# A change to a kernel

A Trainium2 kernel in raw Bass for eight cores. Each change is traced through the code before it is run; then its result is given, and at the end why.

## The inputs

From the reference program:

~~~python
kernel_name = 'mk_seq_preln_d1_jaxref_r4_5c32e5'
_drawn_inputs = setup_inputs
def setup_inputs(seed: int=0):
    np.random.seed(seed)
    _w = jnp.asarray
    def _L0_attn_setup():
        import jax, jax.numpy as jnp
        import numpy as np
        B, T, D, C = (4, 2048, 256, 64)
        key = jax.random.key(seed)
        k1, k2, k3 = jax.random.split(key, 3)
        out = jax.random.normal(k1, (B, T, D), jnp.float32)
        W_write = jax.random.normal(k2, (D, D), jnp.float32) / np.float32(np.sqrt(D))
        W_read = jax.random.normal(k3, (D, D), jnp.float32) / np.float32(np.sqrt(D))
        decay = jnp.float32(4.6)
        log_alpha = jnp.log(jnp.float32(0.03))
        return {'out': out, 'W_write': W_write, 'W_read': W_read, 'decay': decay, 'log_alpha': log_alpha}
    _L0_attn_in = _L0_attn_setup()
    def _L0_ffn_setup():
        import jax, jax.numpy as jnp
        import numpy as np
        HID = 256
        INTER = 1024
        RDIM = 128
        HEADS = 4
        NUM_EXPERTS = 4096
        NUM_KEYS = 128
        TOPK = 8
        B, T = (2, 512)
        key = jax.random.key(seed)
        ks = jax.random.split(key, 8)
        s = lambda fan_in: 1.0 / np.sqrt(fan_in)
        return {'hidden_states': jax.random.normal(ks[0], (B, T, HID), jnp.float32), 'Wq': jax.random.normal(ks[1], (HEADS * RDIM, HID), jnp.float32) * s(HID), 'keys': jax.random.normal(ks[2], (HEADS, NUM_KEYS, 2, RDIM // 2), jnp.float32) * s(RDIM // 2), 'down_embed': jax.random.normal(ks[3], (NUM_EXPERTS, HID), jnp.float32) * 0.02, 'up_embed': jax.random.normal(ks[4], (NUM_EXPERTS, HID), jnp.float32) * 0.02, 'Wg': jax.random.normal(ks[5], (INTER, HID), jnp.float32) * s(HID), 'Wu': jax.random.normal(ks[6], (INTER, HID), jnp.float32) * s(HID), 'Wd': jax.random.normal(ks[7], (HID, INTER), jnp.float32) * s(INTER)}
    _L0_ffn_in = _L0_ffn_setup()
    _d = {'L0_attn_out': _L0_attn_in['out'], 'L0_attn_W_write': _L0_attn_in['W_write'], 'L0_attn_W_read': _L0_attn_in['W_read'], 'L0_attn_decay': _L0_attn_in['decay'], 'L0_attn_log_alpha': _L0_attn_in['log_alpha'], 'L0_ffn_Wq': _L0_ffn_in['Wq'], 'L0_ffn_keys': _L0_ffn_in['keys'], 'L0_ffn_down_embed': _L0_ffn_in['down_embed'], 'L0_ffn_up_embed': _L0_ffn_in['up_embed'], 'L0_ffn_Wg': _L0_ffn_in['Wg'], 'L0_ffn_Wu': _L0_ffn_in['Wu'], 'L0_ffn_Wd': _L0_ffn_in['Wd']}
    _x0 = _d['L0_attn_out']
    _d['L0_attn_out'] = jax.random.normal(jax.random.fold_in(jax.random.key(seed), 1), (8, 512, 256), dtype=_x0.dtype)
    del _x0
    return _d
def setup_inputs(seed=0):
    import zlib
    import numpy as np
    out = dict(_drawn_inputs(seed))
    spreads = {}
    factors = {'L0_ffn_Wq': 8.0, 'L0_ffn_keys': 8.0, 'L0_ffn_down_embed': 8.0, 'L0_ffn_up_embed': 8.0}
    for name, (base, spread) in spreads.items():
        noise = np.random.default_rng([zlib.crc32(name.encode()), seed]).standard_normal(out[name].shape)
        drawn = base * np.exp(spread * noise) if base else spread * noise
        out[name] = jnp.asarray(drawn.astype(out[name].dtype))
    for name, factor in factors.items():
        out[name] = (out[name] * factor).astype(out[name].dtype)
    return out
~~~

## The kernel

This version passes the check below. Parts that the changes do not touch are left out, as marked.

~~~python
from contextlib import ExitStack
import concourse.bass as bass
from concourse import mybir
ALU = mybir.AluOpType
ACT = mybir.ActivationFunctionType
F32, F16, BF16, I32, U32 = mybir.dt.float32, mybir.dt.float16, mybir.dt.bfloat16, mybir.dt.int32, mybir.dt.uint32
AX_X = mybir.AxisListType.X
NCORES = 8
P = 128
T, D = 512, 256
NQ = T // P
KC = D // P
INTER = 1024
NIC = INTER // P
HEADS, NK, TOPK, HALF = 4, 128, 8, 64
PICKS = HEADS * TOPK
NE = 4096
NI = NE // P
EPS = 1e-5
X_SCALE = 2.0 ** 10
W_SCALE = 2.0 ** 14
P_SCALE = 2.0 ** 12
HALVES = ((0, 0), (0, 1), (1, 0))
EXPONENT = 0x7F800000
PIECE = 1024
NPIECE = 2 * KC * NE // PIECE
NDOWN = NPIECE // 2
BLOCKS = NI // NDOWN
NCHUNK = 4
CHUNK = P // NCHUNK
BUILD = CHUNK // 2
QUARTER = CHUNK // 4
NQUARTER = P // QUARTER
def dense_kernel(nc, x, wwrite, wreadT, scalars, wq, keys, down, up, wg, wu, wd,
                 ident_d, diffs_d, causal_d, iota_d, rank_d, umask_d, out):
    ctx = ExitStack()
    with ctx:
        def sbuf(name, cols, dt=F32):
            return ctx.enter_context(nc.sbuf_tensor(name, [P, cols], dt))
        sems = {}
        def sem(name):
            if name not in sems:
                sems[name] = ctx.enter_context(nc.semaphore(name))
            return sems[name]
        class Region:
            def __init__(self, whole, start=0):
                self.whole, self.at = whole, start
            def take(self, n, dt=F32):
                words = n if dt in (F32, I32, U32) else n // 2
                v = self.whole[:, self.at:self.at + words]
                self.at += words
                assert self.at <= self.whole.shape[1], self.at
                return v if dt == F32 else v.bitcast(dt)
# ... lines 54 to 56 left out
        def down_w(s, k, i):
            at = k * BLOCKS * P + (i % BLOCKS) * P
            return parts[:, i // BLOCKS, s, at:at + P]
        def up_w(s, i):
            at = (i % BLOCKS) * D
            return parts[:, NDOWN + i // BLOCKS, s, at:at + D]
# ... lines 63 to 67 left out
        att = [a.take(T - P * s) for s in range(NQ)]
        decay_tab = a.take(T)
        wc = a.take(KC * D).rearrange("p (k d) -> p k d", k=KC)
        x2n = a.take(NQ * D).rearrange("p (q d) -> p q d", q=NQ)
# ... lines 72 to 77 left out
        BLOCKS_RAW = s.at // T
        e = Region(zone, s.at)
        wq_sb = e.take(8 * D)[0:HALF].rearrange("p (g d) -> p g d", g=8)
        keys_sb = e.take(8 * NK)[0:HALF].rearrange("p (g k) -> p g k", g=8)
        ww_sb = e.take(KC * D).rearrange("p (k d) -> p k d", k=KC)
        wr_sb = e.take(KC * D).rearrange("p (k d) -> p k d", k=KC)
        diffs = e.take(T)
# ... lines 85 to 99 left out
        def a_rows(n, part, g):
            at = (part * BUILD + g) * NI
            return a_sb[:, n, :, at:at + NI]
# ... lines 103 to 106 left out
        xperm = s.take(NCHUNK * D).rearrange("p (c d) -> p c d", c=NCHUNK)
        P_LATE = s.at
        p_late = [s.take(NI // 2 * QUARTER * NQ).rearrange("p (i t) -> p i t", i=NI // 2) for _ in range(4)]
        NSCALED = 3
        VECTOR_SCALED = 8
        scaled_sb = sbuf("scaled", NSCALED * PIECE)
        scaled = scaled_sb[:, :].rearrange("p (n c) -> p n c", c=PIECE)
        squared = [scaled[:, n].bitcast(BF16) for n in (0, 1, 0, 2, 2, 2)]
        squared += [late[:, P_LATE + n * PIECE:P_LATE + (n + 1) * PIECE].bitcast(BF16) for n in (0, 1, 0)]
        small = sbuf("small", 6000)
        s = Region(small)
        x2s = s.take(2 * KC * T, F16).rearrange("p (s k t) -> p s k t", s=2, k=KC)
        x1 = s.take(NQ * D).rearrange("p (q d) -> p q d", q=NQ)
        p_late += [x1[:, 2 * n:2 * n + 2].rearrange("p q d -> p (q d)").rearrange("p (i t) -> p i t", i=NI // 2) for n in range(2)]
        top = s.take(2 * NQ * HEADS * TOPK).rearrange("p (g q h k) -> p g q h k", g=2, q=NQ, h=HEADS)
        topi = s.take(2 * NQ * HEADS * TOPK, U32).rearrange("p (g q h k) -> p g q h k", g=2, q=NQ, h=HEADS)
        comb = s.take(HEADS * 64).rearrange("p (h a b) -> p h a b", h=HEADS, a=TOPK)
        best = s.take(NQ * PICKS).rearrange("p (q h k) -> p q h k", q=NQ, h=HEADS)
        besti = s.take(NQ * PICKS, U32)
        rank_of = [s.take(NQ * PICKS, U32) for _ in range(2)]
        pick = [v.bitcast(F32) for v in rank_of]
        topf = s.take(2 * NQ * HEADS * TOPK).rearrange("p (g c r) -> p g c r", g=2, r=8)
        past = s.take(NQ * PICKS)
        esub = s.take(NQ * PICKS)
        esum = s.take(NQ * HEADS)
        table = s.take(3 * NQ * PICKS).rearrange("p (n c) -> p n c", n=3)
        tab16 = s.take(4 * P, F16).rearrange("p (n t) -> p n t", n=4)
        hit_i = s.take(BUILD * NI, F16).rearrange("p (g i) -> p g i", g=BUILD)
        hit_p = s.take(2 * BUILD * NI, F16).rearrange("p (s g i) -> p s g i", s=2, g=BUILD)
        stats = s.take(NQ * 6).rearrange("p (q n) -> p q n", q=NQ)
        mv = s.take(NQ * 2).rearrange("p (q n) -> p q n", q=NQ)
        half_var, std, r0, r1, step, shift = (s.take(NQ) for _ in range(6))
        ident = s.take(P)
        iota = s.take(P, F16)
        rank = s.take(TOPK)
        umask = s.take(NQ)
        scal = s.take(96)
        warm = s.take(P + 512, F16)
        psum = ctx.enter_context(nc.psum_tensor("psum", [P, 8 * 512], F32))
        def bank(n, count=1):
            return psum[:, 512 * n:512 * (n + count)]
        PAIR = (0, 4, 6, 2)
        SCORE_BANK = (4, 5, 0, 1)
        FOLD_BANK = (6, 7, 0, 1)
        WARM_UP = 11
        ACT_FROM, ACT_MASKS = 5, 2
        UP_BANK = (2, 3)
        DOWN_BANK = 6
        TABLE_BANK = 4
        def col(n, k=1):
            return scal[:, n:n + k]
        KF, WG, WU, WD_, DN0, DN, UP, WQ, KEY = range(9)
        mx, mxr, pw, rp, ws = (10 * n for n in range(5))
        SIM_OUT, GATE_IN, H_SCALE, MLP_OUT, Z_IN0, Z_IN, PROB, EXP_OUT = range(50, 58)
        DEC, LA, NEG, POS, NAB, EXPN, LNN, LOGG, ALPHA, EPSILON = range(60, 70)
        SQUARES = 72
        UNUSED = 80
        def weight_parts(m):
            return (kf_s[:, m].rearrange("p k n -> p (k n)"), wgu_s[:, m, 0].rearrange("p k n -> p (k n)"),
                    wgu_s[:, m, 1].rearrange("p k n -> p (k n)"), wd_s[:, m].rearrange("p c d -> p (c d)"))
        LOOK = NDOWN * PIECE // 4
        DOWN_AFTER, TABLES_AFTER = (3, 7), 7
        UP_PIECE_AFTER = (17, 18, 20, 22, 23, 25, 27, 29)
        SCATTER_AFTER = (9, 11, 19, 20, 23, 24, 28, 30)
        SCATTERS_AFTER_UP = (0, 0, 0, 2)
        EXP_AFTER = 3
        DOWN_PIECE_AFTER = (0, 2, 3, 7, 9, 11, 13)
        UP_SQUARES_AFTER = (7, 7, 9)
        KEEP_AFTER = (17, 18, 21, 22, 26, 27)
        EARLY = 6
        ITEMS = [(n // 4, n % 4, range(0, NI // 2)) for n in range(EARLY)]
        ITEMS += [(0, n, range(NI // 2 + h * NI // 4, NI // 2 + (h + 1) * NI // 4)) for h in range(2) for n in range(4)]
        ITEMS += [(1, n, range(0, NI)) for n in (2, 3)] + [(1, n, range(NI // 2, NI)) for n in (0, 1)]
        THIRD, LAST_CUT, WHOLE, ALL_WHOLE = EARLY, EARLY + 4, EARLY + 8, len(ITEMS)
        ITEMS += [(c, e, range(0, NI)) for c in range(2, NCHUNK) for e in range(4)]
        BUILD_AFTER = (ALL_WHOLE - 1, ALL_WHOLE + 1, ALL_WHOLE + 3)
        POOL_LOW = [WHOLE, WHOLE + 1, ALL_WHOLE - 1] + [k for k in range(ALL_WHOLE, len(ITEMS)) if k % 2]
        def g_part(part, k):
            c, e, blocks = ITEMS[k]
            return g_s[:, c % 2, part, blocks[0]:blocks[-1] + 1, e * QUARTER * NQ:(e + 1) * QUARTER * NQ]
        def g_full(k):
            n = len(ITEMS[k][2]) * QUARTER * NQ
            if n < PIECE:
                at = k % 4 * PIECE // 2
                return g32[:, at:at + n].rearrange("p (i t) -> p i t", t=QUARTER * NQ)
            place = k - WHOLE + 2 if k < ALL_WHOLE else (k - ALL_WHOLE) % 4
            whole = g32[:, place * PIECE:(place + 1) * PIECE] if place < 2 else scaled[:, place - 2]
            return whole.rearrange("p (i t) -> p i t", t=QUARTER * NQ)
        def before(k):
            return k - 1 if k == ALL_WHOLE else k - 4
        def g_low_done(engine, k):
            engine.wait_ge(sem("g_lo"), k + 1 - len([m for m in POOL_LOW if m <= k]))
            if k >= POOL_LOW[0]:
                engine.wait_ge(sem("g_lo_pool"), len([m for m in POOL_LOW if m <= k]))
        def g_ready(engine, c, first):
            k = {0: 3, NI // 2: THIRD + 3, 3 * NI // 4: LAST_CUT + 3}[first] if c == 0 else ALL_WHOLE + 4 * c - 5
            engine.wait_ge(sem("g_hi"), k + 1)
            g_low_done(engine, k)
        def g_low(engine, k):
            return engine.tensor_tensor(g_part(1, k), g_full(k), g_part(0, k), ALU.subtract)
        block = ctx.enter_context(nc.Block())
        @block.sync
        def _(sp):
            sp.dma_start(xin[:, 0:2], x.rearrange("(q t) d -> t q d", t=P)[:, 0:2]).then_inc(sem("x_in0"), 16)
            sp.dma_start(col(DEC, 2), scalars).then_inc(sem("scal_in"), 16)
            for dst, src in ((ident, ident_d), (ww_sb, wwrite.rearrange("(k p) d -> p k d", p=P)),
                             (wr_sb, wreadT.rearrange("(k p) d -> p k d", p=P))):
                sp.dma_start(dst, src).then_inc(sem("mat_in"), 16)
            sp.dma_start(diffs, diffs_d).then_inc(sem("diffs_in"), 16)
            sp.dma_start(wq_sb, wq.rearrange("(g n) d -> n g d", n=HALF)).then_inc(sem("wq_in"), 16)
            sp.dma_start(keys_sb, keys).then_inc(sem("key_in"), 16)
            sp.dma_start(causal, causal_d).then_inc(sem("causal_in"), 16)
            sp.dma_start(raw_gu[:, 0:KC * INTER], wg).then_inc(sem("gate_in"), 16)
            sp.dma_start(raw_gu[:, KC * INTER:], wu).then_inc(sem("up_in"), 16)
            sp.dma_start(raw_wd, wd).then_inc(sem("wd_in"), 16)
            for n in range(4):
                sp.dma_start(raw_emb[:, n * LOOK:(n + 1) * LOOK], down[:, n * LOOK:(n + 1) * LOOK]).then_inc(sem(f"dn_in{n}"), 16)
            for dst, src in ((iota, iota_d), (rank, rank_d), (umask, umask_d)):
                sp.dma_start(dst, src).then_inc(sem("const_in"), 16)
            sp.wait_ge(sem("x2_lo"), 2 * KC)
            for n in range(4):
                at = NDOWN * PIECE + n * LOOK
                sp.dma_start(raw_emb[:, at:at + LOOK], up[:, n * LOOK:(n + 1) * LOOK]).then_inc(sem(f"upw_in{n}"), 16)
            sp.wait_ge(sem("gu_full"), NIC)
            for c in range(NCHUNK):
                for q in range(NQ):
                    sp.dma_start(xperm[q:P:NQ, c], x1[c * CHUNK:(c + 1) * CHUNK, q]).then_inc(sem("perm_in"), 16)
            for c in range(NCHUNK):
                sp.wait_ge(sem("fin"), c + 1)
                sp.dma_start(out[c * P:(c + 1) * P], xperm[:, c]).then_inc(sem("stored"), 16)
            sp.wait_ge(sem("stored"), 16 * NCHUNK)
        @block.tensor
        def _(pe):
            def three(dst, stat, mov, ks=KC):
                n = 0
                for k in range(ks):
                    for s, m in HALVES:
                        last = pe.matmul(dst, stat(s, k), mov(m, k), start=(n == 0), stop=(n == 3 * ks - 1))
                        n += 1
                return last
            pe.wait_ge(sem("warm"), 1)
            for _ in range(WARM_UP):
                pe.matmul(bank(3), warm[:, 0:P], warm[:, P:], start=True, stop=True)
            def fold_attention(ec):
                pe.wait_ge(sem("mat_in"), 48)
                for k in range(KC):
                    last = pe.matmul(bank(2)[:, ec * D:(ec + 1) * D], ww_sb[:, k, ec * P:(ec + 1) * P], wr_sb[:, k, :],
                                     start=(k == 0), stop=(k == KC - 1))
                last.then_inc(sem("wc_full"), 1)
            def fold_keys(dc):
                for n in range(2):
                    for g in range(4):
                        last = pe.matmul(bank(FOLD_BANK[2 * dc + n])[:, g * NK:(g + 1) * NK],
                                         wq_sb[:, 4 * n + g, dc * P:(dc + 1) * P], keys_sb[:, 4 * n + g, :], start=True, stop=True)
                    last.then_inc(sem("kf_full"), 1)
            def transposed(dst, src, half, done):
                for q in (2 * half, 2 * half + 1):
                    for kc in range(KC):
                        at = (2 * kc + q % 2) * P
                        last = pe.transpose(dst[:, at:at + P], src[:, q, kc * P:(kc + 1) * P], ident)
                last.then_inc(sem(done), 1)
            fold_attention(0)
            pe.wait_ge(sem("xhat_first"), 1)
            transposed(bank(0), xhat, 0, "t1_full")
            pe.wait_ge(sem("xhat_second"), 1)
            transposed(bank(1), xhat, 1, "t1_full")
            fold_attention(1)
            pe.wait_ge(sem("xT"), 2)
            pe.wait_ge(sem("zero_col"), 1)
            for s in range(NQ):
                for k in range(KC):
                    last = pe.matmul(bank(SCORE_BANK[s])[:, 0:T - P * s], xT[:, k, s * P:(s + 1) * P], xT[:, k, 1 + s * P:1 + T],
                                     start=(k == 0), stop=(k == KC - 1))
                last.then_inc(sem("s_full"), 1)
            pe.wait_ge(sem("wc"), 1)
            for n in range(2):
                for q in (2 * n, 2 * n + 1):
                    for k in range(KC):
                        last = pe.matmul(bank(2 + n)[:, (q % 2) * D:(q % 2 + 1) * D], xT[:, k, 1 + q * P:1 + (q + 1) * P],
                                         wc[:, k, :], start=(k == 0), stop=(k == KC - 1))
                last.then_inc(sem("v_full"), 1)
            def reads(n):
                pe.wait_ge(sem("v_out"), n + 1)
                for q in (2 * n, 2 * n + 1):
                    pe.wait_ge(sem("att"), q + 1)
                    for s in range(q + 1):
                        last = pe.matmul(bank(4 + n)[:, (q % 2) * D:(q % 2 + 1) * D], att[s][:, (q - s) * P:(q - s + 1) * P],
                                         v_sb[:, s, :], start=(s == 0), stop=(s == q))
                last.then_inc(sem("r_full"), 1)
            def second_transpose(half):
                pe.wait_ge(sem("x2n_first"), half + 1)
                pe.wait_ge(sem("x2n_second"), half + 1)
                transposed(bank(2 + half), x2n, half, "t2_full")
            def similarities(q, n):
                pe.wait_ge(sem("x2_hi"), q // 2 + 1)
                for s, m in HALVES:
                    if (s, m) == (1, 0):
                        pe.wait_ge(sem("x2_lo"), KC * (q // 2 + 1))
                    for k in range(KC):
                        last = pe.matmul(bank(PAIR[q] + n), x2s[:, s, k].rearrange("p (t q) -> p q t", q=NQ)[:, q],
                                         kf_s[:, m, k, n * 512:(n + 1) * 512], start=((s, m, k) == (0, 0, 0)),
                                         stop=((s, m, k) == (1, 0, KC - 1)))
                last.then_inc(sem("sim_full"), 1)
            reads(0)
            pe.wait_ge(sem("wq_in"), 16)
            pe.wait_ge(sem("key_in"), 16)
            fold_keys(0)
            pe.wait_ge(sem("att"), NQ)
            fold_keys(1)
            reads(1)
            second_transpose(0)
            pe.wait_ge(sem("kf_lo"), 2 * KC)
            similarities(0, 0)
            pe.wait_ge(sem("x1"), 2)
            similarities(0, 1)
            similarities(1, 0)
            second_transpose(1)
            similarities(1, 1)
            for q in range(2, NQ):
                for n in range(2):
                    similarities(q, n)
            for c in range(NIC):
                if c < 4:
                    pe.wait_ge(sem("sim_out"), 2 * c + 2)
                else:
                    pe.wait_ge(sem("mlp_free"), c - 3)
                for g in range(2):
                    if c == 0:
                        pe.wait_ge(sem(("gate_lo", "up_lo")[g]), 1)
                    if c == NIC // 2:
                        pe.wait_ge(sem("up_lo"), 2)
                    last = three(bank(PAIR[c % 4] + g), lambda s, k: wgu_s[:, s, g, k, c * P:(c + 1) * P],
                                 lambda s, k: x2s[:, s, k])
                last.then_inc(sem("gu_full"), 1)
            def z(i):
                if i < 4:
                    pe.wait_ge(sem("mlp_free"), (5, 8)[i // 2])
                else:
                    pe.wait_ge(sem("z_out"), i - 3)
                pe.wait_ge(sem("emb_lo"), i // BLOCKS + 1)
                three(bank(i % 4), lambda s, k: down_w(s, k, i), lambda s, k: x2s[:, s, k]).then_inc(sem("z_full"), 1)
            def mlp_down(half):
                pe.wait_ge(sem("h_lo"), NIC)
                pe.wait_ge(sem("down_lo"), 1)
                for n in (2 * half, 2 * half + 1):
                    last = three(bank(DOWN_BANK + half)[:, (n % 2) * D:(n % 2 + 1) * D], lambda s, c: h_s[:, s, c, n * P:(n + 1) * P],
                                 lambda s, c: wd_s[:, s, c, :], ks=NIC)
                last.then_inc(sem("down_full"), 1)
            def tables():
                pe.wait_ge(sem("indices"), 1)
                pe.wait_ge(sem("probs"), 1)
                for m in range(3):
                    last = pe.transpose(bank(TABLE_BANK)[:, m * P:(m + 1) * P], table[:, m, :], ident)
                last.then_inc(sem("tab_full"), 1)
            def scatter(n):
                pe.wait_ge(sem("a_built"), n // 2 + 1)
                if n // 2 >= ACT_FROM:
                    pe.wait_ge(sem("a_masked"), n // 2 - ACT_FROM + 1)
                pe.wait_ge(sem("b_built"), n // 2 + 1)
                if n == 0:
                    pe.wait_ge(sem("tab_lo"), 1)
                elif n == 1:
                    pe.wait_ge(sem("x1_mlp"), 2)
                else:
                    pe.wait_ge(sem("p_used"), n - 1)
                    if n - 2 < EARLY:
                        pe.wait_ge(sem("p_late"), n - 1)
                for t in range(QUARTER):
                    g = (n % 2) * QUARTER + t
                    for part in range(2):
                        last = pe.matmul(bank(4 + 2 * (n % 2) + t // 4)[:, (t % 4) * P:(t % 4 + 1) * P],
                                         b_sb[:, n // 2 % 2, g, :], a_rows(n // 2 % 2, part, g),
# ... lines 379 to 412 left out
        def _(act):
            def copy(dst, src, scale=1.0):
                return act.activation(dst, src, ACT.Copy, scale=scale)
            def load_table(func, n):
                act.activation(col(UNUSED + n), col(EPSILON), func).then_inc(sem("table_loaded"), 1)
            def root_of_variance(norm, n):
                tiles = slice(0, NQ) if norm == "ln1" else slice(2 * n, 2 * n + 2)
                act.wait_ge(sem(norm + "_var"), n + 1)
                act.activation(std[:, tiles], mv[:, tiles, 1], ACT.Sqrt, bias=col(EPSILON)).then_inc(sem(norm + "_std"), 1)
            def normalised(norm, n, dst, src, tiles, done):
                act.wait_ge(sem(norm + "_scale"), n + 1)
                for q in tiles:
                    last = act.activation(dst[:, q], src[:, q], ACT.Identity, bias=shift[:, q:q + 1], scale=r1[:, q:q + 1])
                last.then_inc(sem(done), 1)
            act.dma_start(xin[:, 2:], x.rearrange("(q t) d -> t q d", t=P)[:, 2:]).then_inc(sem("x_in1"), 16)
# ... lines 428 to 438 left out
            act.wait_ge(sem("diffs_in"), 16)
            act.activation(decay_tab, diffs, ACT.Exp, scale=col(LOGG)).then_inc(sem("decay_exp"), 1)
            def squares(n, src, into):
                if n >= 2:
                    act.wait_ge(sem("squares"), n)
                act.activation(squared[n][0:src.shape[0]], src, ACT.Square, accum_out=into).then_inc(sem("squares"), 1)
            act.wait_ge(sem("wc_full"), 2)
            copy(wc.rearrange("p k d -> p (k d)"), bank(2), col(ALPHA)).then_inc(sem("wc"), 1)
# ... lines 447 to 455 left out
            def kf_hi(n):
                act.wait_ge(sem("kf_full"), n + 1)
                copy(kf_s[:, 0, n // 2, n % 2 * 512:(n % 2 + 1) * 512], bank(FOLD_BANK[n]), col(ws + KF)).then_inc(sem("kf_hi"), 1)
            def x2_hi(half):
                act.wait_ge(sem("t2_full"), half + 1)
                copy(x2s[:, 0].rearrange("p k (t q) -> p k q t", q=NQ)[:, :, 2 * half:2 * half + 2],
                     bank(2 + half).rearrange("p (k q t) -> p k q t", k=KC, q=2), X_SCALE).then_inc(sem("x2_hi"), 1)
            act.wait_ge(sem("wd_in"), 16)
            squares(1, raw_wd, col(mx + WD_))
            def table_squares(n):
                act.wait_ge(sem(f"dn_in{n}" if n < 4 else f"upw_in{n - 4}"), 16)
                squares(2 + n, raw_emb[:, n * LOOK:(n + 1) * LOOK], col(SQUARES + n) if n else col(mx + DN0))
# ... lines 468 to 484 left out
            def sim_out(q):
                for n in range(2):
                    act.wait_ge(sem("sim_full"), 2 * q + n + 1)
                    copy(sim[:, q, 4 * n:4 * n + 4].rearrange("p g k -> p (g k)"), bank(PAIR[q] + n),
                         col(SIM_OUT)).then_inc(sem("sim_out"), 1)
            def silu_gate(c):
                act.wait_ge(sem("gu_full"), c + 1)
                if c >= 2:
                    act.wait_ge(sem("mlp_free"), c - 1)
                act.activation(gate[:, c % 2], bank(PAIR[c % 4]), ACT.Silu, scale=col(GATE_IN)).then_inc(sem("gate"), 1)
            def h_hi(c):
                act.wait_ge(sem("mlp_free"), c + 1)
                copy(h_s[:, 0, c], h32[:, c % 3]).then_inc(sem("h_hi"), 1)
            def emb_hi(m):
                if m < VECTOR_SCALED:
                    act.wait_ge(sem("dn_scales"), 1 if m < 2 else 2)
                    if m >= NSCALED:
                        act.wait_ge(sem("emb_lo"), m - NSCALED + 1)
                    copy(scaled[:, m % NSCALED], raw_emb[:, m * PIECE:(m + 1) * PIECE], col(ws + (DN0 if m < 2 else DN))).then_inc(sem("dn_scaled"), 1)
                    act.wait_ge(sem("dn_scaled"), m + 1)
                else:
                    act.wait_ge(sem("scaled"), m - VECTOR_SCALED + 1)
                copy(parts[:, m, 0], scaled[:, m % NSCALED]).then_inc(sem("emb_hi"), 1)
            def silu_of(i):
                act.wait_ge(sem("z_full"), i + 1)
                act.activation(silu_z[:, i], bank(i % 4), ACT.Silu, scale=col(Z_IN0 if i < 2 * BLOCKS else Z_IN)).then_inc(sem("z_out"), 1)
            def keep_late(n):
                act.wait_ge(sem("p_used"), n + 1)
                if n == 4:
                    act.wait_ge(sem("perm_in"), 16 * NCHUNK * NQ)
                copy(p_late[n], bank(4 + 2 * (n % 2), 2).rearrange("p (t i) -> p i t", i=NI)[:, NI // 2:]).then_inc(sem("p_late"), 1)
            def g_hi(k):
                act.wait_ge(sem("g32"), k + 1)
                if k == 0:
                    act.wait_ge(sem("z_full"), NI // 2)
                if k == 4:
                    act.wait_ge(sem("z_full"), 3 * NI // 4)
                if k == WHOLE:
                    act.wait_ge(sem("z_full"), NI)
                if ITEMS[k][0] >= 2:
                    act.wait_ge(sem("up"), ITEMS[k][0] - 1)
                copy(g_part(0, k), g_full(k)).then_inc(sem("g_hi"), 1)
# ... lines 527 to 564 left out
                    if i == at:
                        keep_late(n)
                        g_hi(n)
            def mask_rows(n):
                act.wait_ge(sem("p_full"), 2 * (n - 2) + 2)
                act.wait_ge(sem("build_chain"), 3 * n + 3)
                for u in range(NQ - ACT_MASKS, NQ):
                    last = copy(a_sb[:, n % 2, u], hit_p.rearrange("p s g i -> p (s g i)"), umask[:, u:u + 1])
                last.then_inc(sem("a_masked"), 1)
            for k in range(EARLY, len(ITEMS)):
                g_hi(k)
                if k in BUILD_AFTER:
                    mask_rows(ACT_FROM + BUILD_AFTER.index(k))
        @block.vector
        def _(dve):
            def chained(name, between=()):
                count = [0]
                between = list(between)
                def link(ins):
                    count[0] += 1
                    ins.then_inc(sem(name), 1)
                    if between:
                        between.pop(0)()
                    dve.wait_ge(sem(name), count[0])
                return link
            def split(dst, src, scale, hi):
                return dve.scalar_tensor_tensor(dst, src, scale, hi, ALU.mult, ALU.subtract)
            def step_past():
                dve.sem_inc(sem("dve_steps"), 1)
            def moments(src, tiles):
                for q in tiles:
                    last = dve.bn_stats(stats[:, q], src[:, q])
                return last
            def norm_scale(norm, n, tiles, link, left):
                part = slice(tiles[0], tiles[-1] + 1)
                step_past()
                for q in left:
                    last = dve.bn_aggr(mv[:, q], stats[:, q])
                last.then_inc(sem(norm + "_var"), 1)
                dve.wait_ge(sem(norm + "_var"), n + 1)
                link(dve.tensor_scalar(half_var[:, part], mv[:, part, 1], EPS, -0.5, ALU.add, ALU.mult))
                dve.wait_ge(sem(norm + "_std"), n + 1)
                link(dve.reciprocal(r0[:, part], std[:, part]))
                link(dve.tensor_tensor(step[:, part], r0[:, part], r0[:, part], ALU.mult))
                link(dve.tensor_tensor(step[:, part], step[:, part], half_var[:, part], ALU.mult))
                link(dve.scalar_tensor_tensor(r1[:, part], step[:, part], 1.5, r0[:, part], ALU.add, ALU.mult))
                dve.scalar_tensor_tensor(shift[:, part], mv[:, part, 0], -1.0, r1[:, part], ALU.mult, ALU.mult).then_inc(sem(norm + "_scale"), 1)
            def normalise(dst, src, tiles, done):
                for q in tiles:
                    last = dve.tensor_scalar(dst[:, q], src[:, q], mv[:, q, 0:1], r1[:, q:q + 1], ALU.subtract, ALU.mult)
                last.then_inc(sem(done), 1)
            def largest(n, v, done):
                dve.tensor_reduce(col(n), v, AX_X, ALU.max, apply_absolute_value=True).then_inc(sem(done), 1)
            def scales(first, n, link):
                link(dve.tensor_scalar(col(mxr + first, n), col(mxr + first, n), 1e-30, None, ALU.max))
                link(dve.tensor_scalar(col(pw + first, n).bitcast(I32), col(mxr + first, n).bitcast(I32), EXPONENT, None, ALU.bitwise_and))
                link(dve.reciprocal(col(rp + first, n), col(pw + first, n)))
                link(dve.tensor_scalar(col(ws + first, n), col(rp + first, n), W_SCALE, None, ALU.mult))
            def root_scale_steps(first, n):
                return (
                    lambda: dve.tensor_scalar(col(mxr + first, n), col(mxr + first, n), 1e-36, None, ALU.max),
                    lambda: dve.tensor_scalar(col(pw + first, n).bitcast(I32), col(mxr + first, n).bitcast(I32), 1, EXPONENT,
                                              ALU.arith_shift_right, ALU.bitwise_and),
                    lambda: dve.tensor_scalar(col(pw + first, n), col(pw + first, n), 2.0 ** 64, None, ALU.mult),
                    lambda: dve.reciprocal(col(rp + first, n), col(pw + first, n)),
                    lambda: dve.tensor_scalar(col(ws + first, n), col(rp + first, n), W_SCALE, None, ALU.mult),
                )
            def root_scales(first, n, link):
                for run in root_scale_steps(first, n):
                    link(run())
            def log_gamma():
                dve.wait_ge(sem("ln_scal"), 1)
                dve.scalar_tensor_tensor(col(LOGG), col(POS), -1.0, col(LNN), ALU.mult, ALU.subtract).then_inc(sem("log_gamma"), 1)
            dve.memset(warm, 0.0).then_inc(sem("warm"), 1)
            dve.memset(xT[:, :, 0:1], 0.0).then_inc(sem("zero_col"), 1)
            dve.memset(col(EPSILON), EPS).then_inc(sem("epsilon"), 1)
            dve.memset(col(mx + WQ, 2), 0.0).then_inc(sem("max_zero"), 1)
            def aggregate(q):
                return dve.bn_aggr(mv[:, q], stats[:, q])
            for q in range(NQ):
                if q % 2 == 0:
                    dve.wait_ge(sem(f"x_in{q // 2}"), 16)
                moments(xin, (q,)).then_inc(sem("ln1_stats"), 1)
            for q in range(NQ - 1):
                dve.wait_ge(sem("ln1_stats"), q + 1)
                aggregate(q)
            dve.wait_ge(sem("ln1_stats"), NQ)
            norm_scale("ln1", 0, range(NQ), chained("ln1_chain"), (3,))
            normalise(xhat, xin, (0, 1), "xhat_first")
            dve.wait_ge(sem("scal_in"), 16)
            dve.tensor_scalar(col(NEG), col(DEC), -1.0, None, ALU.mult).then_inc(sem("scal_chain"), 1)
            dve.wait_ge(sem("scal_chain"), 1)
            dve.tensor_scalar(col(POS), col(NEG), 0.0, None, ALU.max).then_inc(sem("scal_chain"), 1)
            dve.tensor_tensor(col(NAB), col(NEG), col(DEC), ALU.min).then_inc(sem("scal_chain"), 1)
            for n in range(2):
                dve.wait_ge(sem("t1_full"), n + 1)
                dve.tensor_copy(xT[:, :, 1 + n * T // 2:1 + (n + 1) * T // 2],
                                bank(n).rearrange("p (k t) -> p k t", k=KC)).then_inc(sem("xT"), 1)
            def masked(s):
                dve.wait_ge(sem("s_full"), s + 1)
                dve.tensor_tensor(att[s], bank(SCORE_BANK[s])[:, 0:T - P * s], decay_tab[:, 0:T - P * s], ALU.mult).then_inc(sem("att"), 1)
            log_gamma()
            dve.wait_ge(sem("key_in"), 16)
            dve.wait_ge(sem("max_zero"), 1)
            dve.tensor_reduce(col(mx + KEY)[0:HALF], keys_sb.rearrange("p g k -> p (g k)"), AX_X, ALU.max, apply_absolute_value=True).then_inc(sem("key_max"), 1)
            dve.wait_ge(sem("gate_in"), 16)
            largest(mx + WG, raw_gu[:, 0:KC * INTER], "w_max")
            dve.wait_ge(sem("decay_tab"), 1)
            for s in range(2):
                masked(s)
            dve.wait_ge(sem("key_maxed"), 1)
            dve.tensor_scalar(col(mxr + WQ).bitcast(I32), col(mxr + WQ).bitcast(I32), 1, EXPONENT,
                              ALU.arith_shift_right, ALU.bitwise_and).then_inc(sem("kf_chain"), 1)
            dve.tensor_scalar(col(mxr + KEY).bitcast(I32), col(mxr + KEY).bitcast(I32), EXPONENT, None, ALU.bitwise_and).then_inc(sem("kf_chain"), 1)
            dve.wait_ge(sem("kf_chain"), 1)
            dve.tensor_scalar(col(pw + WQ), col(mxr + WQ), 2.0 ** 64, 2.0 ** -48, ALU.mult, ALU.max).then_inc(sem("kf_chain"), 1)
            dve.wait_ge(sem("kf_chain"), 2)
            dve.tensor_scalar(col(pw + KEY), col(mxr + KEY), 2.0 ** -48, 2.0 * HALF, ALU.max, ALU.mult).then_inc(sem("kf_chain"), 1)
            dve.wait_ge(sem("kf_chain"), 4)
            dve.tensor_tensor(col(pw + KF), col(pw + WQ), col(pw + KEY), ALU.mult).then_inc(sem("kf_chain"), 1)
            dve.wait_ge(sem("kf_chain"), 5)
            dve.reciprocal(col(rp + KF), col(pw + KF)).then_inc(sem("kf_chain"), 1)
            dve.tensor_scalar(col(SIM_OUT), col(pw + KF), 1.0 / (X_SCALE * W_SCALE), None, ALU.mult).then_inc(sem("sim_scale"), 1)
            dve.wait_ge(sem("kf_chain"), 6)
            dve.tensor_scalar(col(ws + KF), col(rp + KF), W_SCALE, None, ALU.mult).then_inc(sem("kf_scales"), 1)
            dve.wait_ge(sem("up_in"), 16)
            largest(mx + WU, raw_gu[:, KC * INTER:], "w_max")
            for s in range(2, NQ):
                masked(s)
            kf_hi, gate_hi, up_hi, down_hi = weight_parts(0)
            kf_lo, gate_lo, up_lo, down_lo = weight_parts(1)
            def kf_low(n):
                at = slice(n % 2 * 512, (n % 2 + 1) * 512)
                dve.wait_ge(sem("kf_hi"), n + 1)
                split(kf_s[:, 1, n // 2, at], bank(FOLD_BANK[n]), col(ws + KF), kf_s[:, 0, n // 2, at]).then_inc(sem("kf_lo"), 1)
            def x2_low(half):
                dve.wait_ge(sem("x2_hi"), half + 1)
                for k in range(KC):
                    hi, lo = (x2s[:, m, k].rearrange("p (t q) -> p q t", q=NQ)[:, 2 * half:2 * half + 2] for m in range(2))
                    split(lo, bank(2 + half)[:, 2 * k * P:2 * (k + 1) * P].rearrange("p (q t) -> p q t", q=2), X_SCALE,
                          hi).then_inc(sem("x2_lo"), 1)
            def down_step(n):
                def run():
                    if n:
                        dve.wait_ge(sem("wd_chain"), n)
                    down_steps[n]().then_inc(sem("wd_chain"), 1)
                return run
            down_steps = root_scale_steps(WD_, 2)
            dve.wait_ge(sem("xsum"), 1)
            def after_attention(n):
                dve.wait_ge(sem("r_full"), n + 1)
                dve.tensor_tensor(x1[:, 2 * n:2 * n + 2].rearrange("p q d -> p (q d)"), bank(4 + n),
                                  xin[:, 2 * n:2 * n + 2].rearrange("p q d -> p (q d)"), ALU.add).then_inc(sem("x1"), 1)
                dve.wait_ge(sem("x1"), n + 1)
            def second_norm(n):
                link = chained(f"ln2_chain{n}")
                link(moments(x1, (2 * n, 2 * n + 1)))
                norm_scale("ln2", n, (2 * n, 2 * n + 1), link, (2 * n, 2 * n + 1))
                normalise(x2n, x1, (2 * n,), "x2n_first")
            after_attention(0)
            second_norm(0)
            for m in (0, 2, 1, 3):
                kf_low(m)
            after_attention(1)
            x2_low(0)
            second_norm(1)
            link = chained("w_chain", [down_step(m) for m in range(len(down_steps))])
            dve.wait_ge(sem("w_maxed"), 1)
            scales(WG, 2, link)
            link(dve.tensor_scalar(col(GATE_IN), col(pw + WG), 1.0 / (X_SCALE * W_SCALE), None, ALU.mult))
            link(dve.tensor_scalar(col(H_SCALE), col(rp + WG), 1.0 / (8 * X_SCALE * W_SCALE), None, ALU.mult))
            dve.wait_ge(sem("wd_chain"), len(down_steps))
            link(dve.tensor_scalar(col(Z_IN0), col(pw + DN0), 1.0 / (X_SCALE * W_SCALE), None, ALU.mult))
            dve.sem_inc(sem("w_scales"), 1)
            dve.sem_inc(sem("dn_scales"), 1)
            x2_low(1)
            raw_up = raw_gu[:, KC * INTER:]
            dve.tensor_scalar(raw_up, raw_up, col(ws + WU), None, ALU.mult).then_inc(sem("up_scaled"), 1)
            dve.tensor_scalar(raw_wd, raw_wd, col(ws + WD_), None, ALU.mult).then_inc(sem("down_scaled"), 1)
            def top8_halves(q):
                dve.wait_ge(sem("sim_out"), 2 * q + 2)
                if q:
                    dve.wait_ge(sem("topped"), q)
                step_past()
                for g in range(8):
                    last = dve.max(top[:, g // 4, q, g % 4], sim[:, q, g])
                last.then_inc(sem("top_chain"), 1)
                dve.wait_ge(sem("top_chain"), 4 * q + 1)
                dve.tensor_tensor(comb, top[:, 0, q, :, :].unsqueeze(3).to_broadcast([P, HEADS, 8, 8]),
                                  top[:, 1, q, :, :].unsqueeze(2).to_broadcast([P, HEADS, 8, 8]), ALU.add).then_inc(sem("top_chain"), 1)
            def top8_pairs(q):
                dve.wait_ge(sem("top_chain"), 4 * q + 1)
                step_past()
                for g in range(8):
                    last = dve.max_index(topi[:, g // 4, q, g % 4], top[:, g // 4, q, g % 4], sim[:, q, g])
                last.then_inc(sem("top_chain"), 1)
                dve.wait_ge(sem("top_chain"), 4 * q + 2)
                step_past()
                for h in range(HEADS):
                    last = dve.max(best[:, q, h], comb[:, h].rearrange("p a b -> p (a b)"))
                last.then_inc(sem("top_chain"), 1)
                dve.wait_ge(sem("top_chain"), 4 * q + 4)
                step_past()
                for h in range(HEADS):
                    last = dve.max_index(besti[:, (q * HEADS + h) * 8:(q * HEADS + h) * 8 + 8], best[:, q, h],
                                         comb[:, h].rearrange("p a b -> p (a b)"))
                last.then_inc(sem("topped"), 1)
            def hidden(c):
                dve.wait_ge(sem("gate"), c + 1)
                if c >= 3:
                    dve.wait_ge(sem("h_lo"), c - 2)
                dve.scalar_tensor_tensor(h32[:, c % 3], bank(PAIR[c % 4] + 1), col(H_SCALE), gate[:, c % 2],
                                         ALU.mult, ALU.mult).then_inc(sem("mlp_free"), 1)
            def ranks():
                dve.wait_ge(sem("topped"), NQ)
                dve.tensor_scalar(rank_of[0], besti, 3, None, ALU.logical_shift_right)
                dve.tensor_scalar(rank_of[1], besti, 7, None, ALU.bitwise_and).then_inc(sem("ranks"), 1)
                dve.wait_ge(sem("ranks"), 1)
                dve.wait_ge(sem("const_in"), 48)
                for g in range(2):
                    dve.tensor_tensor(hit[g], rank_of[g].rearrange("p (g k) -> p g k", k=8).unsqueeze(3).to_broadcast([P, NQ * HEADS, 8, 8]),
                                      rank.unsqueeze(1).unsqueeze(1).to_broadcast([P, NQ * HEADS, 8, 8]),
                                      ALU.is_equal).then_inc(sem("hit"), 1)
                dve.tensor_copy(topf, topi.rearrange("p g q h r -> p g (q h) r")).then_inc(sem("hit"), 1)
                bq = best.rearrange("p q h k -> p (q h) k")
                dve.tensor_tensor(esub.rearrange("p (g k) -> p g k", k=8), bq, bq[:, :, 0:1].to_broadcast([P, NQ * HEADS, 8]),
                                  ALU.subtract).then_inc(sem("esub"), 1)
            def select():
                dve.wait_ge(sem("hit"), 3)
                dve.tensor_tensor(hit_key[0], hit[0], topf[:, 0].unsqueeze(2).to_broadcast([P, NQ * HEADS, 8, 8]), ALU.mult).then_inc(sem("first_keys"), 1)
                dve.wait_ge(sem("first_keys"), 1)
                dve.tensor_reduce(pick[0].rearrange("p (g k) -> p g k", k=8), hit_key[0], AX_X, ALU.add).then_inc(sem("picks"), 1)
                dve.wait_ge(sem("second_keys"), 1)
                dve.tensor_reduce(pick[1].rearrange("p (g k) -> p g k", k=8), hit_key[1], AX_X, ALU.add).then_inc(sem("picks"), 1)
            def indices():
                dve.wait_ge(sem("picks"), 2)
                dve.tensor_scalar(past, pick[0], float(NI), float(P - 1), ALU.is_ge, ALU.mult).then_inc(sem("past"), 1)
                dve.tensor_scalar(table[:, 0], pick[0], float(NI - 1), None, ALU.min)
                dve.wait_ge(sem("past"), 1)
                dve.tensor_tensor(table[:, 1], pick[1], past, ALU.max).then_inc(sem("indices"), 1)
            def softmax():
                link = chained("softmax_chain")
                dve.wait_ge(sem("exped"), 1)
                e3 = esub.rearrange("p (g k) -> p g k", k=8)
                link(dve.tensor_reduce(esum, e3, AX_X, ALU.add))
                link(dve.reciprocal(esum, esum))
                dve.tensor_tensor(table[:, 2, :].rearrange("p (g k) -> p g k", k=8), e3,
                                  esum.unsqueeze(2).to_broadcast([P, NQ * HEADS, 8]), ALU.mult).then_inc(sem("probs"), 1)
            def add_mlp(half):
                dve.wait_ge(sem("down_full"), half + 1)
                dve.wait_ge(sem("perm_in"), 16 * NCHUNK * NQ)
                for n in (2 * half, 2 * half + 1):
                    last = dve.scalar_tensor_tensor(xperm[:, n], bank(DOWN_BANK + half)[:, (n % 2) * D:(n % 2 + 1) * D], col(MLP_OUT),
                                                    xperm[:, n], ALU.mult, ALU.add)
                last.then_inc(sem("x1_mlp"), 1)
# ... lines 820 to 869 left out
            def g_lo(k):
                if k not in POOL_LOW:
                    dve.wait_ge(sem("g_hi"), k + 1)
                    g_low(dve, k).then_inc(sem("g_lo"), 1)
            def emb_scaled(m):
                dve.wait_ge(sem("emb_lo"), m - NSCALED + 1)
                dve.tensor_scalar(scaled[:, m % NSCALED], raw_emb[:, m * PIECE:(m + 1) * PIECE], col(ws + UP), None,
                                  ALU.mult).then_inc(sem("scaled"), 1)
            def finish(c):
                dve.wait_ge(sem("up"), c + 1)
                if c == 0:
                    dve.wait_ge(sem("x1_mlp"), 2)
                dve.scalar_tensor_tensor(xperm[:, c], bank(UP_BANK[c % 2])[:, 0:D], col(EXP_OUT), xperm[:, c],
                                         ALU.mult, ALU.add).then_inc(sem("fin"), 1)
# ... lines 884 to 981 left out
        def _(pool):
            MAX = bass.bass_isa.ReduceOp.max
# ... lines 984 to 987 left out
            pool.wait_ge(sem("decay_exp"), 1)
            pool.tensor_tensor(decay_tab, decay_tab, causal, ALU.mult).then_inc(sem("decay_tab"), 1)
            pool.wait_ge(sem("squares"), 1)
            pool.wait_ge(sem("key_max"), 1)
# ... lines 992 to 1004 left out
            def emb_lo(m):
                pool.wait_ge(sem("emb_hi"), m + 1)
                pool.tensor_tensor(parts[:, m, 1], scaled[:, m % NSCALED], parts[:, m, 0], ALU.subtract).then_inc(sem("emb_lo"), 1)
            def h_lo(c):
                pool.wait_ge(sem("h_hi"), c + 1)
                pool.tensor_tensor(h_s[:, 1, c], h32[:, c % 3], h_s[:, 0, c], ALU.subtract).then_inc(sem("h_lo"), 1)
            def select():
                pool.wait_ge(sem("hit"), 3)
                pool.tensor_tensor(hit_key[1], hit[1], topf[:, 1].unsqueeze(2).to_broadcast([P, NQ * HEADS, 8, 8]), ALU.mult).then_inc(sem("second_keys"), 1)
            def differ(n):
                if n == 0:
                    pool.wait_ge(sem("tab_ij"), 1)
                if n >= 2:
                    pool.wait_ge(sem("p_full"), 2 * (n - 2) + 2)
                pool.tensor_tensor(b_sb[:, n % 2], iota.unsqueeze(1).to_broadcast([P, BUILD, P]),
                                   tab16[:, 1, BUILD * n:BUILD * (n + 1)].unsqueeze(2).to_broadcast([P, BUILD, P]),
                                   ALU.subtract).then_inc(sem("b_differ"), 1)
# ... lines 1022 to 1054 left out
def kernel(L0_attn_out, L0_attn_W_write, L0_attn_W_read, L0_attn_decay, L0_attn_log_alpha, L0_ffn_Wq,
# ... lines 1056 to 1060 left out
    def rows128(w):
        w = np.asarray(w)
        return np.ascontiguousarray(w.reshape(-1, 128, w.shape[1]).transpose(1, 0, 2).reshape(128, -1))
    def one(v):
        return np.ascontiguousarray(np.broadcast_to(np.asarray(v).reshape(1, 1), (128, 1)))
    down = np.asarray(L0_ffn_down_embed).reshape(NDOWN, BLOCKS * P, KC, P).transpose(3, 0, 2, 1).reshape(P, -1)
    lane, tok = np.arange(128)[:, None], np.arange(T)[None, :]
    shared = [
        ("wwrite", np.ascontiguousarray(L0_attn_W_write)),
        ("wreadT", np.ascontiguousarray(np.asarray(L0_attn_W_read).T)),
        ("scalars", np.concatenate([one(L0_attn_decay), one(L0_attn_log_alpha)], axis=1)),
# ... lines 1072 to 1077 left out
        ("wd", rows128(np.asarray(L0_ffn_Wd).T)),
        ("ident", np.eye(128, dtype=np.float32)),
        ("diffs", np.maximum(tok - 1 - lane, 0).astype(np.float32)),
        ("causal", (tok > lane).astype(np.float32)),
# ... lines 1082 to 1087 left out
    arrays, args = {}, [nc.dram_tensor("in_x", [T, D], F32, kind="ExternalInput").ap()]
    for name, arr in shared:
        arrays[f"in_{name}"] = arr
        args.append(nc.dram_tensor(f"in_{name}", arr.shape, mb.dt.from_np(arr.dtype), kind="ExternalInput").ap())
    args.append(nc.dram_tensor("out_0", [T, D], F32, kind="ExternalOutput").ap())
# ... lines 1093 to 1098 left out
~~~

## The check

Each version is built for the chip and then run in the instruction-level simulator with its race detector on. The run must end, and the outputs must be finite and agree with the reference within bounds. A version can fail by a data race, a semaphore race, a deadlock, NaN or inf, wrong values, a read of memory that it has not written, or a refusal by the build. The simulator fills memory that was never written with NaN and refuses most reads of bytes that still belong to an earlier tile. The race detector takes semaphore waits and drains, with what follows from them, as order. Queue order serves between TensorE's matmuls and transposes, except in the row-tile case below; on another engine it does not order a compute instruction's write after an earlier compute instruction's read, whatever the distance. It also counts as data races, when nothing orders them, two engines on one PSUM bank and 32-partition quadrant, reads included; two matmuls from different row tiles of one tiling mode into one bank and quadrant; and two Pool instructions in which different Q7 cores both read or both write the same 16 partitions, the cores being counted from each operand's start partition. A wait on an engine's compute instruction covers its earlier compute instructions. Most reads of SBUF or PSUM bytes last written under another tensor's name are refused, padding included.

## Change 1, to the kernel above

~~~diff
--- before.py
+++ after.py
@@ -265,11 +265,12 @@
                         at = (2 * kc + q % 2) * P
                         last = pe.transpose(dst[:, at:at + P], src[:, q, kc * P:(kc + 1) * P], ident)
                 last.then_inc(sem(done), 1)
-            fold_attention(0)
+            pe.wait_ge(sem("mat_in"), 16)
             pe.wait_ge(sem("xhat_first"), 1)
             transposed(bank(0), xhat, 0, "t1_full")
             pe.wait_ge(sem("xhat_second"), 1)
             transposed(bank(1), xhat, 1, "t1_full")
+            fold_attention(0)
             fold_attention(1)
             pe.wait_ge(sem("xT"), 2)
             pe.wait_ge(sem("zero_col"), 1)
@@ -667,11 +668,11 @@
             dve.wait_ge(sem("key_in"), 16)
             dve.wait_ge(sem("max_zero"), 1)
             dve.tensor_reduce(col(mx + KEY)[0:HALF], keys_sb.rearrange("p g k -> p (g k)"), AX_X, ALU.max, apply_absolute_value=True).then_inc(sem("key_max"), 1)
+            dve.wait_ge(sem("decay_tab"), 1)
+            for s in range(NQ):
+                masked(s)
             dve.wait_ge(sem("gate_in"), 16)
             largest(mx + WG, raw_gu[:, 0:KC * INTER], "w_max")
-            dve.wait_ge(sem("decay_tab"), 1)
-            for s in range(2):
-                masked(s)
             dve.wait_ge(sem("key_maxed"), 1)
             dve.tensor_scalar(col(mxr + WQ).bitcast(I32), col(mxr + WQ).bitcast(I32), 1, EXPONENT,
                               ALU.arith_shift_right, ALU.bitwise_and).then_inc(sem("kf_chain"), 1)
@@ -689,8 +690,6 @@
             dve.tensor_scalar(col(ws + KF), col(rp + KF), W_SCALE, None, ALU.mult).then_inc(sem("kf_scales"), 1)
             dve.wait_ge(sem("up_in"), 16)
             largest(mx + WU, raw_gu[:, KC * INTER:], "w_max")
-            for s in range(2, NQ):
-                masked(s)
             kf_hi, gate_hi, up_hi, down_hi = weight_parts(0)
             kf_lo, gate_lo, up_lo, down_lo = weight_parts(1)
             def kf_low(n):
~~~

### Trace

1. The diff, hunk by hunk.
 - PE stream: `fold_attention(0)` moves from before the two `transposed` calls to after them, next to `fold_attention(1)`. It writes bank 2, columns 0..255, reads `ww_sb` and `wr_sb`, and increments `wc_full`.
 - PE stream: `pe.wait_ge(sem("mat_in"), 16)` is new. It now stands before the transposes, which read `ident` and write banks 0 and 1.
 - DVE stream: the wait on `decay_tab` and all four `masked(s)` now come before the `gate_in` wait and `largest(mx + WG, ...)`. Banks 4, 5, 0, 1, `att[0..3]` and semaphore `att` are touched.
 - DVE stream: the later `masked(2)` and `masked(3)`, after `largest(mx + WU, ...)`, are removed.

2. What raises `mat_in`? The SP loop issues three DMAs, to `ident`, `ww_sb` and `wr_sb`, each with `.then_inc(sem("mat_in"), 16)`. No wait stands between them. The total is 48. The old first PE use waited for 48 inside `fold_attention(0)`, so it could pass only when all three had landed, and the transposes after it had `ident` covered.

3. Does a value of 16 mean that `ident` has landed? The wait would be right if all 16 increments of `ident` landed before any of the other two's. The Trainium skill's DMA page states that completion is not FIFO per issuing engine, that each of up to 16 SDMA engines posts its own +1, and that two DMAs in flight on one semaphore can fill each other's count. So 16 can be made up of, for example, 10 increments of `ident`, 4 of `ww_sb` and 2 of `wr_sb`. The wait can be met by different increments.

4. Does another wait cover `ident` before the first transpose? The PE waits passed by then are `warm` at 1, `mat_in` at 16 and `xhat_first` at 1. `xhat_first` comes from `normalise(xhat, xin, (0, 1), ...)` on DVE. Its printed waits before that are `x_in0`, `x_in1`, and the `ln1` chain with the ACT root; none concerns `mat_in`. `x_in0` is an earlier DMA of the same SP queue and says nothing of `ident`. The ACT lines before the root are partly left out, but a wait for 48 there would not be implied by what is printed. Nothing printed orders the `ident` write before `pe.transpose(..., ident)`.

5. Do other shared semaphores get the same treatment? `const_in` takes three DMAs and is waited at 48. `perm_in` takes 16 DMAs and is waited at `16 * NCHUNK * NQ`. The down pieces have `dn_in0` to `dn_in3`, one each. `mat_in` at 16 of 48 is a partial count with several DMAs outstanding.

6. Is the moved `fold_attention(0)` sound? It still waits for 48, then fills bank 2, columns 0..255; `fold_attention(1)` fills 256..511. ACT waits `wc_full` at 2 before reading bank 2, and PE waits `wc` at 1 before `v_full`'s matmuls write bank 2 again. Warm-up used bank 3. The transposes touch only banks 0 and 1. This part closes.

7. Does the DVE move make a cycle? `masked(s)` needs `s_full` at 1..4 and `decay_tab`. PE raises `s_full` after `xT` at 2 and `zero_col` at 1, both earlier on DVE, with no `w_max` in between. `decay_tab` comes from Pool after `decay_exp` from ACT, which needs `log_gamma()`, still earlier on DVE. For s = 2, 3 the scores go to banks 0 and 1, freed by `xT` at 2. No cycle appears in the printed lines.

8. Does the earlier `att` count release anything early? `reads(0)` waits `att` at 1 and 2; `fold_keys(1)` writes banks 0 and 1 and waits `att` at `NQ`, raised only after `masked(3)` has read bank 1. The increments are still s = 0..3 in order. `att[2]` and `att[3]` are written sooner; the lines that place their region are partly left out, and nothing printed shows another owner of those bytes. This closes as far as printed.

9. Weighing. The reordered DVE work and the bank 2 fold hold. The fault is the wait at 16 on a semaphore that three unordered DMAs raise. It is present on every schedule as an ambiguous wait, and is met at the first transpose. The same flaw leaves the read of `ident` unordered with its load, which would be a data race if that were reported first. The forecast is a semaphore race.

Verdict before the run: it fails with a semaphore race (chance of passing: 5 in 100).

### Result

The version failed with a semaphore race.

~~~text
SemaphoreRace: PE (I-117) waits for semaphore $102 mat_in >= 16, which can be met by SP (I-54) (incremented it to 16) and also by SP (I-56) (incremented it to 48): on hardware the wait may pass after either.
~~~

## Trying a fix

Steps 2 and 3 found it: the PE wait `mat_in >= 16` (I-117) can be met by SP's I-54, reaching 16, or by I-56, reaching 48. `ident` needs a semaphore of its own; `fold_attention` then waits for the two weight loads, 2 × 16 = 32.

~~~diff
--- before.py
+++ after.py
@@ -210,5 +210,6 @@
             sp.dma_start(xin[:, 0:2], x.rearrange("(q t) d -> t q d", t=P)[:, 0:2]).then_inc(sem("x_in0"), 16)
             sp.dma_start(col(DEC, 2), scalars).then_inc(sem("scal_in"), 16)
-            for dst, src in ((ident, ident_d), (ww_sb, wwrite.rearrange("(k p) d -> p k d", p=P)),
+            sp.dma_start(ident, ident_d).then_inc(sem("ident_in"), 16)
+            for dst, src in ((ww_sb, wwrite.rearrange("(k p) d -> p k d", p=P)),
                              (wr_sb, wreadT.rearrange("(k p) d -> p k d", p=P))):
                 sp.dma_start(dst, src).then_inc(sem("mat_in"), 16)
@@ -249,5 +250,5 @@
                 pe.matmul(bank(3), warm[:, 0:P], warm[:, P:], start=True, stop=True)
             def fold_attention(ec):
-                pe.wait_ge(sem("mat_in"), 48)
+                pe.wait_ge(sem("mat_in"), 32)
                 for k in range(KC):
                     last = pe.matmul(bank(2)[:, ec * D:(ec + 1) * D], ww_sb[:, k, ec * P:(ec + 1) * P], wr_sb[:, k, :],
@@ -266,5 +267,5 @@
                         last = pe.transpose(dst[:, at:at + P], src[:, q, kc * P:(kc + 1) * P], ident)
                 last.then_inc(sem(done), 1)
-            pe.wait_ge(sem("mat_in"), 16)
+            pe.wait_ge(sem("ident_in"), 16)
             pe.wait_ge(sem("xhat_first"), 1)
             transposed(bank(0), xhat, 0, "t1_full")
~~~

Only the `ident` load raises `ident_in`, so 16 is its full count, and 32 is the full count of `mat_in`. The transposes stay free of the weight loads. Risks are one more semaphore, a left-out wait for `mat_in` at 48, which would now hang, and a left-out owner of `att[2]` or `att[3]` that the earlier masking meets. None is likely from the printed lines. Chance of passing: 87 in 100.

The patched version passed the check.

The run confirms that `ident_in` at 16 and `mat_in` at 32 cure the fault, with no semaphore shared between `ident` and the weight loads; the patched version was not run on a chip. All of the change's moves stay. The forecast's doubts about left-out `mat_in` waits and owners of `att[2]` and `att[3]` were guesses at left-out lines; the check found no fault there.

## Why change 1 failed

The deciding rule, from the DMA page of the Trainium skill, is that DMAs in flight together on one semaphore can fill each other's count, so a partial count names none of them. Before the change, the 48 in `fold_attention(0)` came before the transposes and required all three loads.

The result on a chip could be wrong: 16 can be reached from partial counts of several loads, and the transposes could then multiply by a stale `ident`. Not run on a chip.

The trace in hindsight. The forecast was right, and steps 2 and 3 decided it. Step 4 rested partly on left-out ACT lines, though the message does not depend on them. The doubts closed in steps 6 to 8 (bank 2, the earlier masks, the left-out owners of `att` bytes) are settled for the checker, since the patched version keeps those moves. The unordered read of `ident` named in step 9 comes from the same wait, and the patched version orders it through `ident_in`.

To carry over. When a wait is lowered to a partial count so that work may start sooner, list every DMA that raises that semaphore and may have been issued before the wait passes; if several of these are in flight together, then of that semaphore's counts only their full total shows that a particular one has landed.
